# A change to a kernel

A Trainium2 kernel in raw Bass for eight cores. Each change is traced through the code before it is run; then its result is given, and at the end why.

## The inputs

From the reference program:

~~~python
kernel_name = 'mk_seq_preln_d1_jaxref_1024_cff915'
def setup_inputs(seed: int = 0):
    np.random.seed(seed)
    _w = jnp.asarray
    def _L0_attn_setup():
        import jax, jax.numpy as jnp
        import numpy as np
        B_SZ, T, D_MODEL, N_STATE = (4, 4096, 1024, 256)
        D_FF = (int(8 / 3 * D_MODEL) + 7) // 8 * 8
        EPS = 1e-06
        def _rmsnorm(x, w):
            rms = jnp.sqrt(jnp.mean(x * x, axis=-1, keepdims=True) + EPS)
            return x / rms * w
        key = jax.random.key(seed)
        ks = jax.random.split(key, 8)
        return {'x': jax.random.normal(ks[0], (B_SZ, T, D_MODEL), dtype=jnp.float32), 'log_lambda': jax.random.normal(ks[1], (N_STATE,), dtype=jnp.float32) * 0.5 + 3.0, 'B_w': jax.random.normal(ks[2], (N_STATE, D_MODEL), dtype=jnp.float32) / np.sqrt(D_MODEL), 'C_w': jax.random.normal(ks[3], (D_MODEL, N_STATE), dtype=jnp.float32) / np.sqrt(N_STATE), 'D_skip': jnp.zeros((D_MODEL,), dtype=jnp.float32), 'ssm_norm_w': jnp.ones((D_MODEL,), dtype=jnp.float32), 'ffn_norm_w': jnp.ones((D_MODEL,), dtype=jnp.float32), 'w1': jax.random.normal(ks[4], (D_FF, D_MODEL), dtype=jnp.float32) / np.sqrt(D_MODEL), 'w2': jax.random.normal(ks[5], (D_MODEL, D_FF), dtype=jnp.float32) / np.sqrt(D_FF), 'w3': jax.random.normal(ks[6], (D_FF, D_MODEL), dtype=jnp.float32) / np.sqrt(D_MODEL)}
    _L0_attn_in = _L0_attn_setup()
    def _L0_ffn_setup():
        import jax, jax.numpy as jnp
        import numpy as np
        EPS = 1e-05
        def rmsnorm(x):
            return x * jax.lax.rsqrt(jnp.mean(x * x, axis=-1, keepdims=True) + EPS)
        def act_quant(x):
            scale = 127.0 / jnp.clip(jnp.max(jnp.abs(x), axis=-1, keepdims=True), 1e-05)
            q = jnp.clip(jnp.round(x * scale), -128.0, 127.0) / scale
            return x + jax.lax.stop_gradient(q - x)
        def weight_quant(w):
            scale = 1.0 / jnp.clip(jnp.mean(jnp.abs(w)), 1e-05)
            q = jnp.clip(jnp.round(w * scale), -1.0, 1.0) / scale
            return w + jax.lax.stop_gradient(q - w)
        def bitlinear(x, w, b):
            xq = act_quant(rmsnorm(x))
            wq = weight_quant(w)
            return jnp.einsum('bsd,fd->bsf', xq, wq) + b
        key = jax.random.key(seed)
        k0, k1, k2 = jax.random.split(key, 3)
        B, S, D, F = (2, 8192, 1024, 4096)
        x = jax.random.normal(k0, (B, S, D), dtype=jnp.float32)
        w1 = jax.random.normal(k1, (F, D), dtype=jnp.float32) * (1.0 / np.sqrt(D))
        b1 = jnp.zeros((F,), dtype=jnp.float32)
        w2 = jax.random.normal(k2, (D, F), dtype=jnp.float32) * (1.0 / np.sqrt(F))
        b2 = jnp.zeros((D,), dtype=jnp.float32)
        return {'x': x, 'w1': w1, 'b1': b1, 'w2': w2, 'b2': b2}
    _L0_ffn_in = _L0_ffn_setup()
    _d = {
        "L0_attn_x": _L0_attn_in["x"],
        "L0_attn_log_lambda": _L0_attn_in["log_lambda"],
        "L0_attn_B_w": _L0_attn_in["B_w"],
        "L0_attn_C_w": _L0_attn_in["C_w"],
        "L0_attn_D_skip": _L0_attn_in["D_skip"],
        "L0_attn_ssm_norm_w": _L0_attn_in["ssm_norm_w"],
        "L0_attn_ffn_norm_w": _L0_attn_in["ffn_norm_w"],
        "L0_attn_w1": _L0_attn_in["w1"],
        "L0_attn_w2": _L0_attn_in["w2"],
        "L0_attn_w3": _L0_attn_in["w3"],
        "L0_ffn_w1": _L0_ffn_in["w1"],
        "L0_ffn_b1": _L0_ffn_in["b1"],
        "L0_ffn_w2": _L0_ffn_in["w2"],
        "L0_ffn_b2": _L0_ffn_in["b2"],
    }
    _x0 = _d["L0_attn_x"]
    _d["L0_attn_x"] = jax.random.normal(jax.random.fold_in(jax.random.key(seed), 1), (8, 4096, 1024), dtype=_x0.dtype)
    del _x0
    return _d
~~~

## The kernel

This version passes the check below. Parts that the changes do not touch are left out, as marked.

~~~python
import contextlib
import numpy as np
import concourse.bass as bass
import concourse.mybir as mybir
from concourse.bass_utils import run_bass_kernel_spmd
F32 = mybir.dt.float32
BF16 = mybir.dt.bfloat16
FP16 = mybir.dt.float16
FP8 = mybir.dt.float8e4
AF = mybir.ActivationFunctionType
ALU = mybir.AluOpType
AX = mybir.AxisListType
D = 1024
NST = 256
F1 = 2736
F2 = 4096
NC = D // 128
NF = 22
FSL = [(i * 128, min(128, F1 - i * 128)) for i in range(NF)]
GROUPS = [(0, 6), (6, 12), (12, 18), (18, 22)]
EPS_LN = 1e-5
EPS_S = 1e-6
EPS_BL = 1e-5
MAGIC = 12582912.0
HALF = 1536.0
PIECES = [(0, c * 128, j * 512) for c in range(8) for j in range(8)]
PIECES += [(1, c * 128, j * 512) for c in range(32) for j in range(2)]
NPC = len(PIECES)
NTQ = 2
class Waits:
    def __init__(self, e):
        self.e = e
        self.passed = {}
    def wait_ge(self, sem, value):
        if value > self.passed.get(sem.name, 0):
            self.passed[sem.name] = value
            self.e.wait_ge(sem, value)
def build(T=4096):
    TT = 256
    NT = T // TT
    NB = T // 128
    nc = bass.Bass("TRN2", target_bir_lowering=False)
    def dram(name, shape, dt, kind):
        return nc.dram_tensor(name, shape, dt, kind=kind)
# ... lines 45 to 59 left out
    out = dram("out", [T, D], F32, "ExternalOutput").ap()
    xqh = dram("xqh", [T, D], BF16, "Internal").ap()
    xoh = dram("xoh", [T, D], F32, "Internal").ap()
    f1h = dram("f1h", [D, F2], FP8, "Internal").ap()
    f2h = dram("f2h", [F2, D], FP8, "Internal").ap()
    FT = (f1T, f2T)
    FH = (f1h, f2h)
    rearr = lambda ap: ap.rearrange("(c p) t -> p c t", p=128)
    brow = lambda t, n: bass.AP(t, 0, [[0, 128], [1, n]])
    rows = lambda ap, k: ap[k * 128:(k + 1) * 128, :]
    es = contextlib.ExitStack()
    sem = lambda name: es.enter_context(nc.semaphore(name))
    sbA = lambda st, name, shape, dt: st.enter_context(nc.sbuf_tensor(name, shape, dt))
    psA = lambda name, shape: es.enter_context(nc.psum_tensor(name, shape, F32))
    IA = sbA(es, "IA", [128, NB], F32)
    SW = sbA(es, "SW", [128, 2], F32)
    NEGH = sbA(es, "NEGH", [128, 2], F32)
    NEG1 = sbA(es, "NEG1", [128, 1], F32)
    s1 = contextlib.ExitStack()
    w1sb = sbA(s1, "w1sb", [128, NC, F1], BF16)
    w3sb = sbA(s1, "w3sb", [128, NC, F1], BF16)
    ZT = sbA(s1, "ZT", [128, NC, TT], BF16)
    UT = sbA(s1, "UT", [128, NC, TT], BF16)
    bwsb = sbA(s1, "bwsb", [128, NC, NST], BF16)
    cwsb = sbA(s1, "cwsb", [128, 2, D], BF16)
    U = sbA(s1, "U", [128, D], BF16)
    Z = [sbA(s1, "Z%d" % b, [128, D], BF16) for b in range(2)]
    BUS = sbA(s1, "BUS", [128, 2, TT], F32)
    HSB = sbA(s1, "HSB", [128, 2, TT], BF16)
    GS = [sbA(s1, "GS%d" % i, [128, TT], BF16) for i in range(3)]
    GV = sbA(s1, "GV", [128, NF, TT], BF16)
    w2sb = sbA(s1, "w2sb", [128, NF, D], BF16)
    X = sbA(s1, "X", [128, 4, D], F32)
    Tb = [sbA(s1, "T%d" % b, [128, D], F32) for b in range(2)]
    Q = sbA(s1, "Q", [128, D], BF16)
    DP = sbA(s1, "DP", [128, D], F32)
    FNW = sbA(s1, "FNW", [128, D], F32)
    TQ = [sbA(s1, "TQ%d" % i, [128, 512], F32) for i in range(NTQ)]
    TM = sbA(s1, "TM", [128, 512], FP8)
    TO = [sbA(s1, "TO%d" % i, [128, 512], FP8) for i in range(2)]
    SUMS = sbA(s1, "SUMS", [128, NPC], F32)
    SM = sbA(s1, "SM", [128, 112], F32)
    spare = iter(range(0, 112, 2))
    def small(n):
        at = [next(spare) for _ in range((n + 1) // 2)][0]
        return SM[:, at:at + n]
    SUM2 = small(2)
    TH = small(4).rearrange("p (a b) -> p a b", a=2)
    LLS = small(2)
    SNWC = small(NC)
    STATE = small(2)
    STA, STE = [[small(12) for b in range(2)] for _ in range(2)]
    MVA, AR, AA, MVE = [[small(2) for b in range(2)] for _ in range(4)]
    NMA, MS, R3, NME, RE, MXE, GE = [[small(1) for b in range(2)] for _ in range(7)]
    ONES = TQ[0]
    s1.close()
    s2 = contextlib.ExitStack()
    f1q = sbA(s2, "f1q", [128, NC, F2], FP8)
# ... lines 118 to 120 left out
    XQT = [sbA(s2, "XQT%d" % i, [128, NC, 128], BF16) for i in range(3)]
    PRE = [sbA(s2, "PRE%d" % i, [128, 512], F32) for i in range(3)]
    SQJ = sbA(s2, "SQJ", [128, 512], BF16)
    MX8 = sbA(s2, "MX8", [128, 8], F32)
    MS8 = sbA(s2, "MS8", [128, 8], F32)
    SC = [sbA(s2, "SC%d" % i, [128, 1], F32) for i in range(2)]
    MR = sbA(s2, "MR", [128, 2], F32)
    R2 = sbA(s2, "R2", [128, 1], F32)
    G2 = sbA(s2, "G2", [128, 1], F32)
    IV = [sbA(s2, "IV%d" % i, [128, 1], F32) for i in range(2)]
    HQ = sbA(s2, "HQ", [128, F2], BF16)
    H = [sbA(s2, "H%d" % i, [128, F2], FP16) for i in range(2)]
    HQT = [sbA(s2, "HQT%d" % i, [128, F2 // 128, 128], BF16) for i in range(2)]
    XO = [sbA(s2, "XO%d" % i, [128, D], F32) for i in range(3)]
# ... lines 135 to 142 left out
    d_wg = [sem("d_wg%d" % g) for g in range(4)]
    d_w2 = [sem("d_w2%d" % h) for h in range(2)]
    d_x = [sem("d_x%d" % s) for s in range(4)]
    d_ut = sem("d_ut")
    d_zt = sem("d_zt")
    d_xo = [sem("d_xo%d" % s) for s in range(4)]
    d_xq = sem("d_xq")
    d_tq = [sem("d_tq%d" % i) for i in range(NTQ)]
    d_ts = [sem("d_ts%d" % i) for i in range(2)]
    a_set = sem("a_set")
    v_set = sem("v_set")
    g_set = sem("g_set")
    v_as = sem("v_as")
    v_w1, v_w2, v_w3, v_xr, v_z = [sem("v_" + k) for k in ("w1", "w2", "w3", "xr", "z")]
    v_sc = sem("v_sc")
# ... lines 158 to 163 left out
    v_tm = sem("v_tm")
    v_tn = sem("v_tn")
    v_th = sem("v_th")
    a_u, a_hs, a_si, a_sq, a_v, a_abs = [sem("a_" + k) for k in
                                         ("u", "hs", "si", "sq", "v", "abs")]
    p_bu, p_y, p_val, p_o, p_th = [sem("p_" + k) for k in
                                           ("bu", "y", "val", "o", "th")]
    g_a, g_r3, g_e1, g_e2 = [sem("g_" + k) for k in ("a", "r3", "e1", "e2")]
# ... lines 172 to 179 left out
    v_pre, v_hm, v_rd, v_xb, v_hf, v_hq, v_fin = [sem("v_" + k) for k in
                                                  ("pre", "hm", "rd", "xb", "hf", "hq", "fin")]
    a_h, a_hsq = sem("a_h"), sem("a_hsq")
    g_sc, g_c = sem("g_sc"), sem("g_c")
    NG = NF
    slot = lambda t, b: 2 * (t % 2) + b
    P1 = {t: range(32 * (t - 1), 32 * t) for t in range(1, 5)}
    P2 = {t: range(13 * (t - 5), min(13 * (t - 4), NPC)) for t in range(5, 15)}
    def piece(ap, i):
        _, r, c = PIECES[i]
        return ap[r:r + 128, c:c + 512]
    def sync_prog(e):
        q = Waits(e)
        def load_x(t, b):
            s = slot(t, b)
            if t >= 2:
                k = 2 * (t - 2) + b
                q.wait_ge(d_xo[s], 16 * (t // 2))
                q.wait_ge(v_es, 3 * (k + 1))
                q.wait_ge(a_v, k + 1)
            elif t == 1:
                q.wait_ge(a_set, NC)
            e.dma_start(out=X[:, s, :], in_=rows(x, 2 * t + b)).then_inc(d_x[s], 16)
        def store_xo(t, b):
            s = slot(t, b)
            q.wait_ge(v_ev, 2 * t + b + 1)
            e.dma_start(out=rows(xoh, 2 * t + b), in_=X[:, s, :]).then_inc(d_xo[s], 16)
        def store_xq(t, b):
            q.wait_ge(v_q, 2 * t + b + 1)
            e.dma_start(out=rows(xqh, 2 * t + b), in_=Q[:]).then_inc(d_xq, 16)
        def turn_u(t, b):
            q.wait_ge(a_u, 2 * t + b + 1)
            if t:
                q.wait_ge(p_bu, t)
            e.dma_start_transpose(out=UT[:, :, b * 128:(b + 1) * 128], in_=U[:]).then_inc(d_ut, 16)
        def turn_z(t, b):
            q.wait_ge(v_z, 2 * t + b + 1)
            if t:
                q.wait_ge(p_val, NG * t)
            e.dma_start_transpose(out=ZT[:, :, b * 128:(b + 1) * 128],
                                  in_=Z[b][:]).then_inc(d_zt, 16)
        for b in range(2):
            load_x(0, b)
        e.dma_start(out=X[:, 2:4, :], in_=rearr(bwT)).then_inc(d_bw, 16)
        for dst, src in ((SNWC[:], snwc), (LLS[:], ll), (DP[:], brow(dsk, D)),
                         (Tb[0][:], brow(snw, D)), (FNW[:], brow(fnw, D))):
            e.dma_start(out=dst, in_=src).then_inc(d_small, 16)
        for b in range(2):
# ... lines 228 to 230 left out
        for b in range(2):
            turn_z(0, b)
        for t in range(NT):
            for b in range(2):
                if t:
                    store_xo(t - 1, b)
                if t and t + 1 < NT:
                    load_x(t + 1, b)
            for b in range(2):
                if t:
                    store_xq(t - 1, b)
            if t == NT - 1:
                q.wait_ge(p_val, NG * NT)
                q.wait_ge(d_ts[0], 16 * (NPC // 2))
                q.wait_ge(d_ts[1], 16 * (NPC // 2))
                for g in range(8):
                    e.dma_start(out=f1q[:, :, g * 512:(g + 1) * 512],
                                in_=rearr(f1h)[:, :, g * 512:(g + 1) * 512]).then_inc(d_f1[g], 16)
            if t + 1 < NT:
                for b in range(2):
                    turn_u(t + 1, b)
                for b in range(2):
                    turn_z(t + 1, b)
        def turn_xq(i):
            q.wait_ge(d_xq, 16 * (i + 1))
            if i >= 3:
                q.wait_ge(p_m6, 8 * (i - 2))
            e.dma_start_transpose(out=XQT[i % 3][:], in_=rows(xqh, i)).then_inc(d_xqt[i % 3], 16)
        def load_xo(i):
            q.wait_ge(d_xo[i % 4], 16 * (i // 4 + 1))
            if i >= 3:
                q.wait_ge(d_out[i % 3], 16 * (i // 3))
            e.dma_start(out=XO[i % 3][:], in_=rows(xoh, i)).then_inc(d_x2[i % 3], 16)
        def turn_hq(i):
            q.wait_ge(v_hq, i + 1)
            if i >= 2:
                q.wait_ge(p_m7, 2 * (i - 1))
            e.dma_start_transpose(out=HQT[i % 2][:], in_=HQ[:]).then_inc(d_hqt, 16)
        def store_out(i):
            q.wait_ge(v_fin, 2 * (i + 1))
            e.dma_start(out=rows(out, i), in_=XO[i % 3][:]).then_inc(d_out[i % 3], 16)
        for i in range(2):
            turn_xq(i)
        e.dma_start(out=B1T[:], in_=brow(b1d, F2)).then_inc(d_b, 16)
        e.dma_start(out=B2T[:], in_=brow(b2d, D)).then_inc(d_b, 16)
        for b in range(2):
            store_xo(NT - 1, b)
        for g in range(4):
            e.dma_start(out=f2q[:, 8 * g:8 * (g + 1), :],
# ... lines 280 to 285 left out
        for b in range(2):
            store_xq(NT - 1, b)
        turn_hq(0)
        for i in range(NB):
# ... lines 290 to 298 left out
    def pool_prog(e):
        q = Waits(e)
        def group(g):
            f0, f1 = GROUPS[g]
            c0, c1 = f0 * 128, min(f1 * 128, F1)
            for w, wT in ((w1sb, w1T), (w3sb, w3T)):
                e.dma_start(out=w[:, :, c0:c1], in_=rearr(wT)[:, :, c0:c1]).then_inc(d_wg[g], 16)
        def stats_a(t, b):
# ... lines 307 to 319 left out
            q.wait_ge(g_a, 4 * k + 3)
            e.tensor_scalar(out=NMA[b][:], in0=MVA[b][:, 0:1], scalar1=AA[b][:, 0:1],
                            scalar2=-1.0, op0=ALU.mult, op1=ALU.mult).then_inc(g_a, 1)
        def stats_z(t, b):
            k = 2 * t + b
            q.wait_ge(a_sq, k + 1)
            if t:
                q.wait_ge(v_z, k - 1)
                q.wait_ge(g_r3, 2 * (k - 1))
            e.tensor_scalar(out=MS[b][:], in0=MS[b][:], scalar1=1.0, scalar2=EPS_S,
                            op0=ALU.mult, op1=ALU.add).then_inc(g_r3, 1)
            q.wait_ge(g_r3, 2 * k + 1)
            e.tensor_tensor(out=R3[b][:], in0=MS[b][:], in1=NEGH[:, 0:1],
                            op=ALU.pow).then_inc(g_r3, 1)
        def stats_e(t, b):
            k = 2 * t + b
            q.wait_ge(v_es, 3 * (k + 1))
            if t:
                q.wait_ge(a_v, k - 1)
                q.wait_ge(g_e2, 4 * (k - 1))
            e.tensor_scalar(out=NME[b][:], in0=MVE[b][:, 0:1], scalar1=-1.0, scalar2=0.0,
                            op0=ALU.mult, op1=ALU.add).then_inc(g_e1, 1)
            e.tensor_scalar(out=RE[b][:], in0=MVE[b][:, 1:2], scalar1=1.0 + EPS_BL,
                            scalar2=EPS_BL * EPS_LN, op0=ALU.mult, op1=ALU.add).then_inc(g_e1, 1)
            q.wait_ge(g_e1, 3 * k + 2)
            e.tensor_tensor(out=RE[b][:], in0=RE[b][:], in1=NEGH[:, 0:1],
                            op=ALU.pow).then_inc(g_e1, 1)
        def scale_e(t, b):
            k = 2 * t + b
            q.wait_ge(v_mx, k + 1)
            q.wait_ge(g_e1, 3 * (k + 1))
            if t:
                q.wait_ge(v_q1, k - 1)
            e.tensor_scalar(out=MXE[b][:], in0=MXE[b][:], scalar1=RE[b][:], scalar2=1e-5,
                            op0=ALU.mult, op1=ALU.max).then_inc(g_e2, 1)
            q.wait_ge(g_e2, 4 * k + 1)
            e.tensor_scalar(out=IA[:, k:k + 1], in0=MXE[b][:], scalar1=1.0 / 127.0, scalar2=0.0,
                            op0=ALU.mult, op1=ALU.add).then_inc(g_e2, 1)
            q.wait_ge(g_set, 3)
            e.tensor_tensor(out=GE[b][:], in0=MXE[b][:], in1=NEG1[:], op=ALU.pow).then_inc(g_e2, 1)
            q.wait_ge(g_e2, 4 * k + 3)
            e.tensor_scalar(out=GE[b][:], in0=GE[b][:], scalar1=RE[b][:], scalar2=127.0,
                            op0=ALU.mult, op1=ALU.mult).then_inc(g_e2, 1)
        def load_1(i):
            if i >= NTQ:
                q.wait_ge(a_abs, i - NTQ + 1)
            e.dma_start(out=TQ[i % NTQ][:], in_=piece(FT[PIECES[i][0]], i)).then_inc(
                d_tq[i % NTQ], 16)
        def load_2(i):
            if i >= NTQ:
                q.wait_ge(v_tn, i - NTQ + 1)
            else:
                q.wait_ge(p_th, 1)
            n = NPC + i
            e.dma_start(out=TQ[n % NTQ][:], in_=piece(FT[PIECES[i][0]], i)).then_inc(
                d_tq[n % NTQ], 16)
        def store_2(i):
            q.wait_ge(v_tn, i + 1)
            e.dma_start(out=piece(FH[PIECES[i][0]], i), in_=TO[i % 2][:]).then_inc(d_ts[i % 2], 16)
        e.memset(NEGH[:], -0.5).then_inc(g_set, 1)
        e.memset(SUMS[:], 0.0).then_inc(g_set, 1)
        e.memset(NEG1[:], -1.0).then_inc(g_set, 1)
# ... lines 382 to 392 left out
            stats_z(0, b)
        for h in range(2):
            e.dma_start(out=w2sb[:, 11 * h:11 * (h + 1), :],
                        in_=rearr(w2T)[:, 11 * h:11 * (h + 1), :]).then_inc(d_w2[h], 16)
        def pieces(t, n):
            for _ in range(n):
                if t in P1 and nxt[0] < P1[t].stop:
                    load_1(nxt[0])
                    nxt[0] += 1
                elif t in P2 and nxt[1] < P2[t].stop:
                    if nxt[1] >= NTQ:
                        store_2(nxt[1] - NTQ)
                    load_2(nxt[1])
                    nxt[1] += 1
        nxt = [0, 0]
        for t in range(NT):
            last = t + 1 == NT
            for fs in range(NF):
                if t in P1 or fs in (2, 6, 9):
                    pieces(t, 1)
                if t and fs == 0:
                    stats_e(t - 1, 1)
                if t and fs == 1:
                    scale_e(t - 1, 0)
                if t and fs == 5:
                    scale_e(t - 1, 1)
                if not last and fs == 4:
                    stats_a(t + 1, 0)
                if not last and fs == 8:
                    stats_a(t + 1, 1)
                if not last and fs == 19:
                    stats_z(t + 1, 0)
                if not last and fs == 21:
                    stats_z(t + 1, 1)
            pieces(t, 10)
            if t + 1 not in P2 and t in P2:
                for i in range(NPC - NTQ, NPC):
                    store_2(i)
            stats_e(t, 0)
        stats_e(NT - 1, 1)
        for b in range(2):
            scale_e(NT - 1, b)
        def scale_in(i):
            q.wait_ge(g_e2, 4 * (i + 1))
            q.wait_ge(v_th, 5)
            if i >= 2:
                q.wait_ge(v_pre, 8 * (i - 1))
            e.tensor_scalar(out=SC[i % 2][:], in0=IA[:, i:i + 1], scalar1=SW[:, 0:1], scalar2=1.0,
                            op0=ALU.mult, op1=ALU.mult).then_inc(g_sc, 1)
        def chain(i):
            n = 6 * i
            q.wait_ge(v_rd, 2 * (i + 1))
            e.tensor_scalar(out=R2[:], in0=MR[:, 1:2], scalar1=1.0 / F2, scalar2=EPS_BL,
                            op0=ALU.mult, op1=ALU.add).then_inc(g_c, 1)
            q.wait_ge(g_c, n + 1)
            e.tensor_tensor(out=R2[:], in0=R2[:], in1=NEGH[:, 0:1], op=ALU.pow).then_inc(g_c, 1)
            q.wait_ge(g_c, n + 2)
            e.tensor_scalar(out=MR[:, 0:1], in0=MR[:, 0:1], scalar1=R2[:], scalar2=1e-5,
                            op0=ALU.mult, op1=ALU.max).then_inc(g_c, 1)
            q.wait_ge(g_c, n + 3)
            if i:
                q.wait_ge(v_hf, i)
            e.tensor_tensor(out=G2[:], in0=MR[:, 0:1], in1=NEG1[:], op=ALU.pow).then_inc(g_c, 1)
            q.wait_ge(g_c, n + 4)
            e.tensor_scalar(out=G2[:], in0=G2[:], scalar1=R2[:], scalar2=127.0,
                            op0=ALU.mult, op1=ALU.mult).then_inc(g_c, 1)
            if i >= 2:
                q.wait_ge(v_fin, 2 * (i - 1))
            e.tensor_scalar(out=IV[i % 2][:], in0=MR[:, 0:1], scalar1=SW[:, 1:2],
                            scalar2=1.0 / 127.0, op0=ALU.mult, op1=ALU.mult).then_inc(g_c, 1)
        for i in range(2):
            scale_in(i)
        for i in range(NB):
            chain(i)
            if i + 2 < NB:
                scale_in(i + 2)
    def act_prog(e):
        q = Waits(e)
        q.wait_ge(d_small, 80)
        q.wait_ge(d_bw, 16)
        for c in range(NC):
            e.activation(out=bwsb[:, c, :], in_=X[:, 2:4, :].rearrange(
                "p a (c n) -> p (a c) n", c=4)[:, c, :], func=AF.Copy,
                scale=SNWC[:, c:c + 1]).then_inc(a_set, 1)
        e.activation(out=LLS[:], in_=LLS[:], func=AF.Sigmoid).then_inc(a_set, 1)
        def u(t, b):
            k = 2 * t + b
            q.wait_ge(g_a, 4 * (k + 1))
            if k:
                q.wait_ge(d_ut, 16 * k)
            e.activation(out=U[:], in_=X[:, slot(t, b), :], func=AF.Identity, bias=NMA[b][:],
                         scale=AA[b][:, 0:1]).then_inc(a_u, 1)
        def hs(t):
            q.wait_ge(v_sc, 3 * t + 2)
            if t:
                q.wait_ge(p_y, 2 * t)
            e.activation(out=HSB[:], in_=BUS[:], func=AF.Copy).then_inc(a_hs, 1)
        def square(t, b):
            k = 2 * t + b
            q.wait_ge(v_w3, k + 1)
            if t:
                q.wait_ge(d_zt, 32 * t)
                q.wait_ge(g_r3, 2 * (k - 1))
            e.activation(out=Z[b][:], in_=Tb[b][:], func=AF.Square, scale=1.0 / 32.0,
                         accum_out=MS[b][:]).then_inc(a_sq, 1)
        def silu(t, fs):
            n = NF * t + fs
            fsz = FSL[fs][1]
            q.wait_ge(p_val, n + 1)
            if n >= 3:
                q.wait_ge(v_gv, n - 2)
            e.activation(out=GS[n % 3][0:fsz, :], in_=psG[n % 3][0:fsz, 0:TT],
                         func=AF.Silu).then_inc(a_si, 1)
        def centre(t, b):
            k = 2 * t + b
            q.wait_ge(g_e1, 3 * k + 3)
            if t + 1 < NT:
                q.wait_ge(v_z, k + 3)
            e.activation(out=Tb[b][:], in_=X[:, slot(t, b), :], func=AF.Identity,
                         bias=NME[b][:], scale=1.0).then_inc(a_v, 1)
        def abs_pieces(t, n):
            for _ in range(n):
                if t in P1 and nxt[0] < P1[t].stop:
                    i = nxt[0]
                    q.wait_ge(d_tq[i % NTQ], 16 * (i // NTQ + 1))
                    q.wait_ge(g_set, 2)
                    if i:
                        q.wait_ge(a_abs, i)
                    e.activation(out=TQ[i % NTQ][:], in_=TQ[i % NTQ][:], func=AF.Abs,
                                 accum_out=SUMS[:, i:i + 1]).then_inc(a_abs, 1)
                    nxt[0] += 1
        for b in range(2):
            u(0, b)
        hs(0)
        for b in range(2):
            square(0, b)
        nxt = [0]
        for t in range(NT):
            last = t + 1 == NT
            for fs in range(NF):
                silu(t, fs)
                abs_pieces(t, 1)
                if t and fs == 2:
                    centre(t - 1, 1)
                if not last and fs == 8:
                    u(t + 1, 0)
                if not last and fs == 11:
                    u(t + 1, 1)
                if not last and fs == 16:
                    hs(t + 1)
                if not last and fs == 19:
                    square(t + 1, 0)
                if not last and fs == 21:
                    square(t + 1, 1)
            abs_pieces(t, 10)
            centre(t, 0)
        centre(NT - 1, 1)
        for i in range(NB):
            for g in range(8):
                n = 8 * i + g
                q.wait_ge(v_pre, n + 1)
                if i >= 2:
                    q.wait_ge(v_hq, i - 1)
                e.activation(out=H[i % 2][:, g * 512:(g + 1) * 512], in_=PRE[n % 3][:],
                             func=AF.Gelu).then_inc(a_h, 1)
                q.wait_ge(a_h, n + 1)
                if n:
                    q.wait_ge(a_hsq, n)
                if i:
                    q.wait_ge(v_rd, 2 * i)
                e.activation(out=SQJ[:], in_=H[i % 2][:, g * 512:(g + 1) * 512], func=AF.Square,
                             accum_out=MS8[:, g:g + 1]).then_inc(a_hsq, 1)
    def pe_prog(e):
        q = Waits(e)
        def bu(t):
            if t == 0:
                q.wait_ge(a_set, NC)
            else:
                q.wait_ge(v_sc, 3 * t - 1)
            if t == 6:
                q.wait_ge(v_th, 2)
            q.wait_ge(d_ut, 32 * (t + 1))
            for n in range(2):
                for c in range(NC):
                    mm = e.matmul(psBU[:, n * TT:(n + 1) * TT], bwsb[:, c, n * 128:(n + 1) * 128],
                                  UT[:, c, :], start=(c == 0), stop=(c == NC - 1))
            mm.then_inc(p_bu, 1)
        def y(t, b):
            if t == 0:
                q.wait_ge(d_cw, 16)
            q.wait_ge(a_hs, t + 1)
            if t >= 2:
                q.wait_ge(v_ev, 2 * (t - 2) + b + 1)
            for h in range(2):
                for n in range(2):
                    mm = e.matmul(psO[b][:, h * 512:(h + 1) * 512],
                                  HSB[:, n, b * 128:(b + 1) * 128],
                                  cwsb[:, n, h * 512:(h + 1) * 512], start=(n == 0), stop=(n == 1))
            mm.then_inc(p_y, 1)
        def gate_val(t, fs):
            n = NF * t + fs
            off, fsz = FSL[fs]
            if t == 0:
                for g in range(4):
                    if fs == GROUPS[g][0]:
                        q.wait_ge(d_wg[g], 32)
            q.wait_ge(d_zt, 32 * (t + 1))
            if n >= 3:
                q.wait_ge(v_gv, n - 2)
            for k, w in enumerate((w1sb, w3sb)):
                for c in range(NC):
                    mm = e.matmul(psG[n % 3][0:fsz, k * TT:(k + 1) * TT], w[:, c, off:off + fsz],
                                  ZT[:, c, :], start=(c == 0), stop=(c == NC - 1))
            mm.then_inc(p_val, 1)
# ... lines 607 to 625 left out
        for t in range(NT):
# ... lines 627 to 637 left out
            if t == 4:
                q.wait_ge(v_th, 2)
                e.matmul(psBU[:, 0:2], ONES[:, 0:128], SUM2[:], start=True,
                         stop=True).then_inc(p_th, 1)
        def up(i):
            q.wait_ge(d_xqt[i % 3], 16 * (i // 3 + 1))
            for g in range(8):
                n = 8 * i + g
                if i == 0:
                    q.wait_ge(d_f1[g], 16)
                    q.wait_ge(v_gv, NF * NT)
                if n >= 4:
                    q.wait_ge(v_pre, n - 3)
# ... lines 651 to 655 left out
        def dn(i):
            if i < 2:
                q.wait_ge(v_ev, 2 * (NT - 1) + i + 1)
            else:
                q.wait_ge(v_fin, 2 * (i - 1))
# ... lines 661 to 674 left out
    def dve_prog(e):
        q = Waits(e)
        def stats(t, b):
            k = 2 * t + b
            s = slot(t, b)
            q.wait_ge(d_x[s], 16 * (t // 2 + 1))
            if t:
                q.wait_ge(g_a, 4 * (k - 1))
                q.wait_ge(v_w2, k - 1)
                q.wait_ge(v_as, 3 * (k - 1))
            for h in range(2):
                e.bn_stats(out=STA[b][:, 6 * h:6 * h + 6], in_=X[:, s, h * 512:(h + 1) * 512]).then_inc(v_as, 1)
            q.wait_ge(v_as, 3 * k + 2)
            e.bn_aggr(out=MVA[b][:], in_=STA[b]).then_inc(v_as, 1)
        def skip_1(t, b):
            k = 2 * t + b
            q.wait_ge(g_a, 4 * (k + 1))
            q.wait_ge(v_set, 2)
            if t >= 2:
                q.wait_ge(v_q, k - 3)
            if t:
                q.wait_ge(v_z, k - 1)
            e.tensor_scalar(out=Tb[b][:], in0=DP[:], scalar1=AA[b][:, 0:1], scalar2=AA[b][:, 1:2],
                            op0=ALU.mult, op1=ALU.add).then_inc(v_w1, 1)
        def skip_2(t, b):
            k = 2 * t + b
            q.wait_ge(v_w1, k + 1)
            e.scalar_tensor_tensor(out=Tb[b][:], in0=X[:, slot(t, b), :], scalar=MVA[b][:, 0:1],
                                   in1=Tb[b][:], op0=ALU.subtract, op1=ALU.mult).then_inc(v_w2, 1)
        def scan(t):
            for n in range(2):
# ... lines 706 to 718 left out
        def add_y(t, b):
            k = 2 * t + b
            q.wait_ge(p_y, k + 1)
            q.wait_ge(v_w2, k + 1)
            e.tensor_tensor(out=Tb[b][:], in0=Tb[b][:], in1=psO[b][:], op=ALU.add).then_inc(v_w3, 1)
        def skip_x(t, b):
            k = 2 * t + b
            xs = X[:, slot(t, b), :]
            q.wait_ge(v_w3, k + 1)
            e.tensor_tensor(out=xs, in0=xs, in1=Tb[b][:], op=ALU.add).then_inc(v_xr, 1)
        def norm_z(t, b):
            k = 2 * t + b
            q.wait_ge(g_r3, 2 * (k + 1))
            q.wait_ge(d_small, 80)
            e.scalar_tensor_tensor(out=Z[b][:], in0=Tb[b][:], scalar=R3[b][:], in1=FNW[:],
                                   op0=ALU.mult, op1=ALU.mult).then_inc(v_z, 1)
        def gate_val(t, fs):
            n = NF * t + fs
            fsz = FSL[fs][1]
            q.wait_ge(a_si, n + 1)
            q.wait_ge(p_val, n + 1)
            if t:
                q.wait_ge(p_o, 2 * t)
            e.tensor_tensor(out=GV[0:fsz, fs, :], in0=GS[n % 3][0:fsz, :],
                            in1=psG[n % 3][0:fsz, TT:2 * TT], op=ALU.mult).then_inc(v_gv, 1)
        def add_out(t, b):
            k = 2 * t + b
            xs = X[:, slot(t, b), :]
            q.wait_ge(p_o, k + 1)
            q.wait_ge(v_xr, k + 1)
            e.tensor_tensor(out=xs, in0=xs, in1=psO[b][:], op=ALU.add).then_inc(v_ev, 1)
            q.wait_ge(v_ev, k + 1)
            if t:
                q.wait_ge(g_e1, 3 * (k - 1))
                q.wait_ge(v_es, 3 * (k - 1))
            for h in range(2):
                e.bn_stats(out=STE[b][:, 6 * h:6 * h + 6],
                           in_=X[:, slot(t, b), h * 512:(h + 1) * 512]).then_inc(v_es, 1)
            q.wait_ge(v_es, 3 * k + 2)
            e.bn_aggr(out=MVE[b][:], in_=STE[b]).then_inc(v_es, 1)
        def peak(t, b):
            k = 2 * t + b
            q.wait_ge(a_v, k + 1)
            if t:
                q.wait_ge(g_e2, 4 * (k - 1))
            e.tensor_reduce(out=MXE[b][:], in_=Tb[b][:], axis=AX.X, op=ALU.max,
                            apply_absolute_value=True).then_inc(v_mx, 1)
        def quant(t, b):
            k = 2 * t + b
            q.wait_ge(g_e2, 4 * (k + 1))
            e.tensor_scalar(out=Tb[b][:], in0=Tb[b][:], scalar1=GE[b][:], scalar2=MAGIC,
                            op0=ALU.mult, op1=ALU.add).then_inc(v_q1, 1)
            q.wait_ge(v_q1, k + 1)
            if k:
                q.wait_ge(d_xq, 16 * k)
            e.tensor_scalar(out=Q[:], in0=Tb[b][:], scalar1=-MAGIC, scalar2=None,
                            op0=ALU.add).then_inc(v_q, 1)
        def tern(t, n):
            for _ in range(n):
                if t in P2 and nxt[0] < P2[t].stop:
                    i = nxt[0]
                    wi = PIECES[i][0]
                    m = NPC + i
                    w = TQ[m % NTQ]
                    q.wait_ge(v_th, 5)
                    q.wait_ge(d_tq[m % NTQ], 16 * (m // NTQ + 1))
                    if i:
                        q.wait_ge(v_tn, i)
                    e.tensor_scalar(out=TM[:], in0=w[:], scalar1=TH[:, 0, wi:wi + 1], scalar2=None,
                                    op0=ALU.is_gt, saturate=False).then_inc(v_tm, 1)
                    q.wait_ge(v_tm, i + 1)
                    if i >= 2:
                        q.wait_ge(d_ts[i % 2], 16 * (i // 2))
                    e.scalar_tensor_tensor(out=TO[i % 2][:], in0=w[:], scalar=TH[:, 1, wi:wi + 1],
                                           in1=TM[:], op0=ALU.is_lt, op1=ALU.subtract,
                                           reverse1=True, saturate=False).then_inc(v_tn, 1)
                    nxt[0] += 1
        e.memset(STATE[:], 0.0).then_inc(v_set, 1)
        for b in range(2):
            stats(0, b)
        q.wait_ge(d_small, 80)
        e.tensor_tensor(out=DP[:], in0=DP[:], in1=Tb[0][:], op=ALU.mult).then_inc(v_set, 1)
        for b in range(2):
            skip_1(0, b)
# ... lines 803 to 807 left out
        for b in range(2):
            norm_z(0, b)
        nxt = [0]
        for t in range(NT):
            last = t + 1 == NT
            for fs in range(NF):
                gate_val(t, fs)
                if t and fs == 1:
                    peak(t - 1, 0)
                if t and fs == 3:
                    quant(t - 1, 0)
                if t and fs == 5:
                    peak(t - 1, 1)
                if t and fs == 7:
                    quant(t - 1, 1)
                if fs in (2, 6, 9):
                    tern(t, 1)
                if last:
                    continue
                if fs == 4:
                    stats(t + 1, 0)
                if fs == 8:
# ... lines 830 to 838 left out
                if fs == 20:
                    skip_x(t + 1, 0)
            if not last:
                norm_z(t + 1, 0)
                skip_x(t + 1, 1)
                norm_z(t + 1, 1)
            if t == 4:
                q.wait_ge(a_abs, NPC)
                e.tensor_reduce(out=SUM2[:], in_=SUMS[:].rearrange("p (a b) -> p a b", a=2),
                                axis=AX.X, op=ALU.add).then_inc(v_th, 1)
                e.memset(ONES[:, 0:128], 1.0).then_inc(v_th, 1)
            tern(t, 5)
            add_out(t, 0)
            tern(t, 5)
            add_out(t, 1)
            if t == 4:
                q.wait_ge(p_th, 1)
                e.tensor_scalar(out=SW[:], in0=psBU[:, 0:2], scalar1=1.0 / (D * F2), scalar2=1e-5,
                                op0=ALU.mult, op1=ALU.max).then_inc(v_th, 1)
                q.wait_ge(v_th, 3)
                e.tensor_scalar(out=TH[:, 0, :], in0=SW[:], scalar1=0.5, scalar2=None,
                                op0=ALU.mult).then_inc(v_th, 1)
                e.tensor_scalar(out=TH[:, 1, :], in0=SW[:], scalar1=-0.5, scalar2=None,
                                op0=ALU.mult).then_inc(v_th, 1)
        for b in range(2):
            peak(NT - 1, b)
        for b in range(2):
            quant(NT - 1, b)
        def pre(i, g):
            n = 8 * i + g
            q.wait_ge(p_m6, n + 1)
            q.wait_ge(g_sc, i + 1)
            q.wait_ge(d_b, 32)
            if n >= 3:
                q.wait_ge(a_h, n - 2)
            e.scalar_tensor_tensor(out=PRE[n % 3][:], in0=PS6[n % 4][:], scalar=SC[i % 2][:],
                                   in1=B1T[:, g * 512:(g + 1) * 512], op0=ALU.mult,
                                   op1=ALU.add).then_inc(v_pre, 1)
        def hmax(i, g):
            n = 8 * i + g
            q.wait_ge(a_h, n + 1)
            if i:
                q.wait_ge(v_rd, 2 * i)
            e.tensor_reduce(out=MX8[:, g:g + 1], in_=H[i % 2][:, g * 512:(g + 1) * 512], axis=AX.X,
                            op=ALU.max, apply_absolute_value=True).then_inc(v_hm, 1)
        def first(i):
            for g in range(8):
                pre(i, g)
                if g:
                    hmax(i, g - 1)
            hmax(i, 7)
            q.wait_ge(v_hm, 8 * (i + 1))
            q.wait_ge(a_hsq, 8 * (i + 1))
            if i:
                q.wait_ge(g_c, 6 * i)
            e.tensor_reduce(out=MR[:, 0:1], in_=MX8[:], axis=AX.X, op=ALU.max).then_inc(v_rd, 1)
            e.tensor_reduce(out=MR[:, 1:2], in_=MS8[:], axis=AX.X, op=ALU.add).then_inc(v_rd, 1)
        def quant_h(i):
            q.wait_ge(g_c, 6 * i + 5)
            e.tensor_scalar(out=H[i % 2][:], in0=H[i % 2][:], scalar1=G2[:], scalar2=HALF,
                            op0=ALU.mult, op1=ALU.add).then_inc(v_hf, 1)
            q.wait_ge(v_hf, i + 1)
            if i:
                q.wait_ge(d_hqt, 16 * i)
            e.tensor_scalar(out=HQ[:], in0=H[i % 2][:], scalar1=-HALF, scalar2=None,
                            op0=ALU.add).then_inc(v_hq, 1)
        def skip_b(i):
            q.wait_ge(d_x2[i % 3], 16 * (i // 3 + 1))
            e.tensor_tensor(out=XO[i % 3][:], in0=XO[i % 3][:], in1=B2T[:],
                            op=ALU.add).then_inc(v_xb, 1)
        def final(i):
            q.wait_ge(v_xb, i + 1)
            q.wait_ge(g_c, 6 * (i + 1))
            for h in range(2):
                hs = slice(h * 512, (h + 1) * 512)
                q.wait_ge(p_m7, 2 * i + h + 1)
                e.scalar_tensor_tensor(out=XO[i % 3][:, hs], in0=psO[i % 2][:, hs],
                                       scalar=IV[i % 2][:], in1=XO[i % 3][:, hs], op0=ALU.mult,
                                       op1=ALU.add).then_inc(v_fin, 1)
# ... lines 918 to 957 left out
def kernel(**inputs):
    x = np.asarray(inputs["L0_attn_x"], dtype=np.float32)
    B = x.shape[0]
# ... lines 961 to 971 left out
~~~

## The check

Each version is built for the chip and then run in the instruction-level simulator with its race detector on. The run must end, and the outputs must be finite and agree with the reference within bounds. A version can fail by a data race, a semaphore race, a deadlock, NaN or inf, wrong values, a read of memory that it has not written, or a refusal by the build. The simulator fills memory that was never written with NaN and refuses most reads of bytes that still belong to an earlier tile.

## Change 1, to the kernel above

~~~diff
--- before.py
+++ after.py
@@ -26,7 +26,7 @@
 PIECES = [(0, c * 128, j * 512) for c in range(8) for j in range(8)]
 PIECES += [(1, c * 128, j * 512) for c in range(32) for j in range(2)]
 NPC = len(PIECES)
-NTQ = 2
+NTQ = 4
 class Waits:
     def __init__(self, e):
         self.e = e
@@ -82,8 +82,6 @@
     UT = sbA(s1, "UT", [128, NC, TT], BF16)
     bwsb = sbA(s1, "bwsb", [128, NC, NST], BF16)
     cwsb = sbA(s1, "cwsb", [128, 2, D], BF16)
-    U = sbA(s1, "U", [128, D], BF16)
-    Z = [sbA(s1, "Z%d" % b, [128, D], BF16) for b in range(2)]
     BUS = sbA(s1, "BUS", [128, 2, TT], F32)
     HSB = sbA(s1, "HSB", [128, 2, TT], BF16)
     GS = [sbA(s1, "GS%d" % i, [128, TT], BF16) for i in range(3)]
@@ -91,7 +89,7 @@
     w2sb = sbA(s1, "w2sb", [128, NF, D], BF16)
     X = sbA(s1, "X", [128, 4, D], F32)
     Tb = [sbA(s1, "T%d" % b, [128, D], F32) for b in range(2)]
-    Q = sbA(s1, "Q", [128, D], BF16)
+    R = [sbA(s1, "R%d" % b, [128, D], BF16) for b in range(2)]
     DP = sbA(s1, "DP", [128, D], F32)
     FNW = sbA(s1, "FNW", [128, D], F32)
     TQ = [sbA(s1, "TQ%d" % i, [128, 512], F32) for i in range(NTQ)]
@@ -146,8 +144,9 @@
     d_ut = sem("d_ut")
     d_zt = sem("d_zt")
     d_xo = [sem("d_xo%d" % s) for s in range(4)]
-    d_xq = sem("d_xq")
+    d_xq = [sem("d_xq%d" % b) for b in range(2)]
     d_tq = [sem("d_tq%d" % i) for i in range(NTQ)]
+    d_tw = [sem("d_tw%d" % i) for i in range(NTQ)]
     d_ts = [sem("d_ts%d" % i) for i in range(2)]
     a_set = sem("a_set")
     v_set = sem("v_set")
@@ -185,6 +184,8 @@
     slot = lambda t, b: 2 * (t % 2) + b
     P1 = {t: range(32 * (t - 1), 32 * t) for t in range(1, 5)}
     P2 = {t: range(13 * (t - 5), min(13 * (t - 4), NPC)) for t in range(5, 15)}
+    P2_FIRST = min(P2)
+    TERN = (2, 6, 9, 14, 16, 17)
     def piece(ap, i):
         _, r, c = PIECES[i]
         return ap[r:r + 128, c:c + 512]
@@ -206,18 +207,18 @@
             e.dma_start(out=rows(xoh, 2 * t + b), in_=X[:, s, :]).then_inc(d_xo[s], 16)
         def store_xq(t, b):
             q.wait_ge(v_q, 2 * t + b + 1)
-            e.dma_start(out=rows(xqh, 2 * t + b), in_=Q[:]).then_inc(d_xq, 16)
+            e.dma_start(out=rows(xqh, 2 * t + b), in_=R[b][:]).then_inc(d_xq[b], 16)
         def turn_u(t, b):
             q.wait_ge(a_u, 2 * t + b + 1)
             if t:
                 q.wait_ge(p_bu, t)
-            e.dma_start_transpose(out=UT[:, :, b * 128:(b + 1) * 128], in_=U[:]).then_inc(d_ut, 16)
+            e.dma_start_transpose(out=UT[:, :, b * 128:(b + 1) * 128], in_=R[b][:]).then_inc(d_ut, 16)
         def turn_z(t, b):
             q.wait_ge(v_z, 2 * t + b + 1)
             if t:
                 q.wait_ge(p_val, NG * t)
             e.dma_start_transpose(out=ZT[:, :, b * 128:(b + 1) * 128],
-                                  in_=Z[b][:]).then_inc(d_zt, 16)
+                                  in_=R[b][:]).then_inc(d_zt, 16)
         for b in range(2):
             load_x(0, b)
         e.dma_start(out=X[:, 2:4, :], in_=rearr(bwT)).then_inc(d_bw, 16)
@@ -252,7 +253,7 @@
                 for b in range(2):
                     turn_z(t + 1, b)
         def turn_xq(i):
-            q.wait_ge(d_xq, 16 * (i + 1))
+            q.wait_ge(d_xq[i % 2], 16 * (i // 2 + 1))
             if i >= 3:
                 q.wait_ge(p_m6, 8 * (i - 2))
             e.dma_start_transpose(out=XQT[i % 3][:], in_=rows(xqh, i)).then_inc(d_xqt[i % 3], 16)
@@ -360,19 +361,11 @@
             q.wait_ge(g_e2, 4 * k + 3)
             e.tensor_scalar(out=GE[b][:], in0=GE[b][:], scalar1=RE[b][:], scalar2=127.0,
                             op0=ALU.mult, op1=ALU.mult).then_inc(g_e2, 1)
-        def load_1(i):
-            if i >= NTQ:
-                q.wait_ge(a_abs, i - NTQ + 1)
+        def load_2(i):
+            if i < NTQ:
+                q.wait_ge(p_th, 1)
             e.dma_start(out=TQ[i % NTQ][:], in_=piece(FT[PIECES[i][0]], i)).then_inc(
-                d_tq[i % NTQ], 16)
-        def load_2(i):
-            if i >= NTQ:
-                q.wait_ge(v_tn, i - NTQ + 1)
-            else:
-                q.wait_ge(p_th, 1)
-            n = NPC + i
-            e.dma_start(out=TQ[n % NTQ][:], in_=piece(FT[PIECES[i][0]], i)).then_inc(
-                d_tq[n % NTQ], 16)
+                d_tw[i % NTQ], 16)
         def store_2(i):
             q.wait_ge(v_tn, i + 1)
             e.dma_start(out=piece(FH[PIECES[i][0]], i), in_=TO[i % 2][:]).then_inc(d_ts[i % 2], 16)
@@ -396,20 +389,16 @@
                         in_=rearr(w2T)[:, 11 * h:11 * (h + 1), :]).then_inc(d_w2[h], 16)
         def pieces(t, n):
             for _ in range(n):
-                if t in P1 and nxt[0] < P1[t].stop:
-                    load_1(nxt[0])
+                if t in P2 and nxt[0] < P2[t].stop:
+                    i = nxt[0]
+                    store_2(i)
+                    if i + NTQ < NPC:
+                        load_2(i + NTQ)
                     nxt[0] += 1
-                elif t in P2 and nxt[1] < P2[t].stop:
-                    if nxt[1] >= NTQ:
-                        store_2(nxt[1] - NTQ)
-                    load_2(nxt[1])
-                    nxt[1] += 1
-        nxt = [0, 0]
+        nxt = [0]
         for t in range(NT):
             last = t + 1 == NT
             for fs in range(NF):
-                if t in P1 or fs in (2, 6, 9):
-                    pieces(t, 1)
                 if t and fs == 0:
                     stats_e(t - 1, 1)
                 if t and fs == 1:
@@ -424,14 +413,16 @@
                     stats_z(t + 1, 0)
                 if not last and fs == 21:
                     stats_z(t + 1, 1)
-            pieces(t, 10)
-            if t + 1 not in P2 and t in P2:
-                for i in range(NPC - NTQ, NPC):
-                    store_2(i)
+                if fs in TERN:
+                    pieces(t, 1)
+            pieces(t, 3)
             stats_e(t, 0)
+            pieces(t, 4)
+            if t + 1 == P2_FIRST:
+                for i in range(NTQ):
+                    load_2(i)
+        scale_e(NT - 1, 0)
         stats_e(NT - 1, 1)
-        for b in range(2):
-            scale_e(NT - 1, b)
         def scale_in(i):
             q.wait_ge(g_e2, 4 * (i + 1))
             q.wait_ge(v_th, 5)
@@ -462,6 +453,7 @@
                             scalar2=1.0 / 127.0, op0=ALU.mult, op1=ALU.mult).then_inc(g_c, 1)
         for i in range(2):
             scale_in(i)
+        scale_e(NT - 1, 1)
         for i in range(NB):
             chain(i)
             if i + 2 < NB:
@@ -478,9 +470,11 @@
         def u(t, b):
             k = 2 * t + b
             q.wait_ge(g_a, 4 * (k + 1))
-            if k:
-                q.wait_ge(d_ut, 16 * k)
-            e.activation(out=U[:], in_=X[:, slot(t, b), :], func=AF.Identity, bias=NMA[b][:],
+            if t == 1:
+                q.wait_ge(d_zt, 32)
+            elif t > 1:
+                q.wait_ge(d_xq[b], 16 * (t - 1))
+            e.activation(out=R[b][:], in_=X[:, slot(t, b), :], func=AF.Identity, bias=NMA[b][:],
                          scale=AA[b][:, 0:1]).then_inc(a_u, 1)
         def hs(t):
             q.wait_ge(v_sc, 3 * t + 2)
@@ -490,10 +484,10 @@
         def square(t, b):
             k = 2 * t + b
             q.wait_ge(v_w3, k + 1)
-            if t:
-                q.wait_ge(d_zt, 32 * t)
+            q.wait_ge(d_ut, 32 * (t + 1))
+            if t:
                 q.wait_ge(g_r3, 2 * (k - 1))
-            e.activation(out=Z[b][:], in_=Tb[b][:], func=AF.Square, scale=1.0 / 32.0,
+            e.activation(out=R[b][:], in_=Tb[b][:], func=AF.Square, scale=1.0 / 32.0,
                          accum_out=MS[b][:]).then_inc(a_sq, 1)
         def silu(t, fs):
             n = NF * t + fs
@@ -510,16 +504,20 @@
                 q.wait_ge(v_z, k + 3)
             e.activation(out=Tb[b][:], in_=X[:, slot(t, b), :], func=AF.Identity,
                          bias=NME[b][:], scale=1.0).then_inc(a_v, 1)
+        def load_abs(i):
+            e.dma_start(out=TQ[i % NTQ][:], in_=piece(FT[PIECES[i][0]], i)).then_inc(
+                d_tq[i % NTQ], 16)
         def abs_pieces(t, n):
             for _ in range(n):
                 if t in P1 and nxt[0] < P1[t].stop:
                     i = nxt[0]
                     q.wait_ge(d_tq[i % NTQ], 16 * (i // NTQ + 1))
                     q.wait_ge(g_set, 2)
-                    if i:
-                        q.wait_ge(a_abs, i)
                     e.activation(out=TQ[i % NTQ][:], in_=TQ[i % NTQ][:], func=AF.Abs,
                                  accum_out=SUMS[:, i:i + 1]).then_inc(a_abs, 1)
+                    if i and i - 1 + NTQ < NPC:
+                        q.wait_ge(a_abs, i)
+                        load_abs(i - 1 + NTQ)
                     nxt[0] += 1
         for b in range(2):
             u(0, b)
@@ -531,7 +529,8 @@
             last = t + 1 == NT
             for fs in range(NF):
                 silu(t, fs)
-                abs_pieces(t, 1)
+                if fs not in (2, 8, 11, 16, 19, 21):
+                    abs_pieces(t, 1)
                 if t and fs == 2:
                     centre(t - 1, 1)
                 if not last and fs == 8:
@@ -544,7 +543,10 @@
                     square(t + 1, 0)
                 if not last and fs == 21:
                     square(t + 1, 1)
-            abs_pieces(t, 10)
+            if t == 0:
+                for i in range(NTQ):
+                    load_abs(i)
+            abs_pieces(t, 16)
             centre(t, 0)
         centre(NT - 1, 1)
         for i in range(NB):
@@ -730,7 +732,7 @@
             k = 2 * t + b
             q.wait_ge(g_r3, 2 * (k + 1))
             q.wait_ge(d_small, 80)
-            e.scalar_tensor_tensor(out=Z[b][:], in0=Tb[b][:], scalar=R3[b][:], in1=FNW[:],
+            e.scalar_tensor_tensor(out=R[b][:], in0=Tb[b][:], scalar=R3[b][:], in1=FNW[:],
                                    op0=ALU.mult, op1=ALU.mult).then_inc(v_z, 1)
         def gate_val(t, fs):
             n = NF * t + fs
@@ -769,19 +771,20 @@
             e.tensor_scalar(out=Tb[b][:], in0=Tb[b][:], scalar1=GE[b][:], scalar2=MAGIC,
                             op0=ALU.mult, op1=ALU.add).then_inc(v_q1, 1)
             q.wait_ge(v_q1, k + 1)
-            if k:
-                q.wait_ge(d_xq, 16 * k)
-            e.tensor_scalar(out=Q[:], in0=Tb[b][:], scalar1=-MAGIC, scalar2=None,
+            if t + 1 < NT:
+                q.wait_ge(d_zt, 32 * (t + 2))
+            else:
+                q.wait_ge(d_xq[b], 16 * t)
+            e.tensor_scalar(out=R[b][:], in0=Tb[b][:], scalar1=-MAGIC, scalar2=None,
                             op0=ALU.add).then_inc(v_q, 1)
         def tern(t, n):
             for _ in range(n):
                 if t in P2 and nxt[0] < P2[t].stop:
                     i = nxt[0]
                     wi = PIECES[i][0]
-                    m = NPC + i
-                    w = TQ[m % NTQ]
+                    w = TQ[i % NTQ]
                     q.wait_ge(v_th, 5)
-                    q.wait_ge(d_tq[m % NTQ], 16 * (m // NTQ + 1))
+                    q.wait_ge(d_tw[i % NTQ], 16 * (i // NTQ + 1))
                     if i:
                         q.wait_ge(v_tn, i)
                     e.tensor_scalar(out=TM[:], in0=w[:], scalar1=TH[:, 0, wi:wi + 1], scalar2=None,
@@ -820,7 +823,7 @@
                     peak(t - 1, 1)
                 if t and fs == 7:
                     quant(t - 1, 1)
-                if fs in (2, 6, 9):
+                if fs in TERN:
                     tern(t, 1)
                 if last:
                     continue
@@ -847,9 +850,12 @@
                 e.tensor_reduce(out=SUM2[:], in_=SUMS[:].rearrange("p (a b) -> p a b", a=2),
                                 axis=AX.X, op=ALU.add).then_inc(v_th, 1)
                 e.memset(ONES[:, 0:128], 1.0).then_inc(v_th, 1)
-            tern(t, 5)
+            tern(t, 3)
             add_out(t, 0)
-            tern(t, 5)
+            if last:
+                peak(t, 0)
+                quant(t, 0)
+            tern(t, 4)
             add_out(t, 1)
             if t == 4:
                 q.wait_ge(p_th, 1)
@@ -860,10 +866,6 @@
                                 op0=ALU.mult).then_inc(v_th, 1)
                 e.tensor_scalar(out=TH[:, 1, :], in0=SW[:], scalar1=-0.5, scalar2=None,
                                 op0=ALU.mult).then_inc(v_th, 1)
-        for b in range(2):
-            peak(NT - 1, b)
-        for b in range(2):
-            quant(NT - 1, b)
         def pre(i, g):
             n = 8 * i + g
             q.wait_ge(p_m6, n + 1)
@@ -884,6 +886,10 @@
         def first(i):
             for g in range(8):
                 pre(i, g)
+                if i == 0 and g == 2:
+                    peak(NT - 1, 1)
+                if i == 0 and g == 4:
+                    quant(NT - 1, 1)
                 if g:
                     hmax(i, g - 1)
             hmax(i, 7)
~~~

### Trace

1. Hunks in order.
- `NTQ` 2→4: `TQ`, `d_tq`.
- `U`, `Z`, `Q` go; `R[2]` bf16 comes.
- `d_xq` becomes two semaphores; `d_tw[4]` is new; `P2_FIRST`, `TERN` are new.
- sync: `store_xq`, `turn_u`, `turn_z`, `turn_xq` use `R[b]`, `d_xq[b]`.
- pool: `load_1` goes; `load_2` uses `d_tw`; `pieces` stores, then loads; the counts change; `scale_e(NT-1, ·)` moves.
- act: `u` and `square` write `R[b]` with new waits; `load_abs` is issued here; the `a_abs` wait moves.
- dve: `norm_z` and `quant` write `R[b]`; `tern` uses `d_tw`; peak and quant of the last block move, partly into `first(0)`.

2. Space. Removed per partition: U 2048, Z 4096, Q 2048, in all 8192 bytes. Added: R 4096, two TQ 4096, also 8192. The s1 total is unchanged, so the limit is not approached any closer. Semaphores grow by seven (1 + 2 + 4); the printed names stay below the 256 on the core, of which some are reserved.

3. The phase-2 overlay shifts, since tensors after `cwsb` move down by 6144 bytes. Offsets within s1: w1sb and w3sb end at 87552, ZT 91648, UT 95744, bwsb 99840, cwsb 103936, BUS 105984, HSB 107008, GS 108544, GV 119808, w2sb 164864, X 181248, Tb 189440, R 193536. Lines 118 to 120 are left out; with f2q, B1T and B2T at the shapes their uses show, HQ sits near 99.5–107.7K, H[0] to 115.9K, H[1] to 124K, HQT to 140.5K, XO to 152.8K. Can a late `quant(NT-1, 1)` collide with these? X, Tb and R lie above them all. New overlap pairs are HQ with BUS/HSB/GS0 and H[0] with GS/GV. GS and GV: the first Gelu waits `v_pre`, `pre` waits `p_m6`, and `up(0)` waits `v_gv, NF * NT`; the matmuls reading GV precede `up` on TensorE, where the Trainium skill's TensorE page says matmuls complete in program order. HSB, and BUS as `hs` reads it, were consumed before `p_y`, which `add_y` awaited; the DVE copy of BUS into STATE precedes the `v_gv` increments that `up(0)` waits for. HQT and XO over w2sb come after `store_xo(NT-1, b)`, which waits `v_ev`, so all `p_o` are past.

4. Life of `R[b]`. Per block: `u(t)` → `turn_u` → `square(t)` → `norm_z(t)` → `turn_z` → `quant(t-1)` → `store_xq` → `u(t+1)`.
- t=0: `u(0)` finds R fresh. `square(0)` waits `d_ut, 32`, both transposes. `norm_z(0)` waits `g_r3`, which follows `a_sq`.
- t=1: `u(1)` waits `d_zt, 32`, so both z(0) transposes have read R. `square(1)` waits `d_ut, 64`.
- `quant(0, b)` in loop 1 waits `d_zt, 32 * 2` = 64: z(1) is out.
- t=2: `u(2, b)` waits `d_xq[b], 16`: store 0 is done.
- Middle, t=9: `u` waits 128 = eight stores, t 0 to 7. Correct.
- Last: `quant(14)` waits `d_zt, 512` = 16 blocks × 32; `quant(15)` waits `d_xq[b], 240` = 15 stores.
The removed `d_zt` wait in `square` is covered through `u`.

5. Is any of those waits ambiguous between two DMAs? The Trainium skill's DMA page warns that intermediate values of a shared semaphore say nothing. The new `d_zt` and `d_ut` waits ask for totals of both issued transposes. Each `d_xq[b]` has one store in flight, because `u(t+2, b)` waits the earlier store before the chain reaches the next. `turn_xq(31)` wants `d_xq[1]` at 256 = 16 stores.

6. Can `u` block in a cycle? ACT at fs 8 of loop t runs `u(t+1, 0)`, needing `store_xq(t-1, 0)`, hence `quant(t-1, 0)` at DVE fs 3, which needs pool `scale_e` at fs 1. `u(t+1, 1)` at fs 11 needs DVE fs 7 and pool fs 5. ACT has already issued silu 8 and 11 by then, so DVE is fed. Sync reaches `store_xq(t-1, b)` after `load_x(t+1, b)`, which needs `a_v` from centre at ACT fs 2. Every edge points backwards.

7. First pass over weights. `load_abs(0..3)` issues at the end of ACT's t=0. At i=1: `abs(1)` is issued, `a_abs` ≥ 1 is awaited, then `load_abs(4)` overwrites TQ[0], read by piece 0. i=5: piece 8 into TQ[0] after `a_abs` 5, so piece 4 is finished. i=124 loads 127; at i=125 the bound 128 stops it. `d_tq[3]` ends at 32 × 16, and piece 127 waits 16*(31+1) = 512. Per t there are 16 fs slots plus 16 = 32, matching `P1`. The dropped wait before `abs(i)` guarded nothing shared: slots and SUMS columns differ. A plain DMA from the ACT queue is allowed.

8. `ONES = TQ[0]`: the memset comes after `a_abs, NPC`; the matmul raises `p_th`; `load_2(0..3)` waits `p_th, 1` at the end of pool's t=4. Readers and writers of all four slots are thus ordered.

9. Second pass. `tern` per t: 6 + 3 + 4 = 13 on both engines. `tern(0)` waits `d_tw[0]` 16. Pool `store_2(0)` waits `v_tn, 1`, then `load_2(4)` into TQ[0]: its unguarded form is closed by that wait. i=60: store after `v_tn` 61, load 64; `tern(64)` waits 16*17 = 272, matching load 64 being the seventeenth in slot 0. i=123 loads 127; later ones only store. t=14 takes 11. `d_ts` reaches 64 × 16 each, as sync awaits. `tern(i)` needs store i-2, always earlier in pool order.

10. Pool pieces now block on the matching tern; does DVE meanwhile need a later pool item? At fs 2, 6, 9 pool has already run `scale_e` (fs 1, 5) and `stats_a` (fs 4, 8). At 14, 16, 17 pool's next item is `stats_z` at 19, needed on DVE only by `norm_z` after the loop. Parts of DVE's fs 8 to 20 are left out, but the printed waits there, those of `tern` apart, need from pool only `g_a`, already given. After the loop, pool `pieces(t, 3)`, `stats_e(t, 0)`, `pieces(t, 4)` mirrors DVE's tern 3, add_out, tern 4. No loop.

11. Tail. DVE runs `add_out(15, 0)`, then `peak(15, 0)` on `a_v` 31; ACT `centre(15, 0)` needs `g_e1` 93 from `stats_e(15, 0)`, already queued. Pool `scale_e(15, 0)` gives `g_e2` 124 for the quant. Then `add_out(15, 1)`, `stats_e(15, 1)`, `centre(15, 1)`, `a_v` 32. Pool does `scale_in(0)` and `scale_in(1)` before `scale_e(15, 1)`, so `pre(0, 0..2)` has `g_sc`. `peak(15, 1)` raises `v_mx` 32, `scale_e` gives 128, and `quant(15, 1)` proceeds after `pre(0, 4)`; that needs `p_m6` 5, while `up` needs only `v_pre` 1 there. Sync's `store_xq(15, 1)` waits `v_q` 32; B1T, B2T, f1q and XQT are issued before it. Lines 280 to 285 are left out and are not judged.

12. Weighing. The riskiest access is the triple use of `R[b]`, above all `quant` writing over z while its transpose may read it; `q.wait_ge(d_zt, 32 * (t + 2))` closes it. The second is `load_2` without its own wait, closed by `store_2`. No fault remains in the printed lines, so the forecast is that the version should pass.

Verdict before the run: it passes the check (chance of passing: 88 in 100).

### Result

The version passed the check. It also gave the right result on a Trainium2 chip.

## Why change 1 passed

A near version failed with a data race:

~~~text
RaceCondition: Single-core race (core 0)
WRITE(H0) without proper synchronization with prior op READ(R1) that updates d_xq1 to 256, but this WRITE only waited on d_xq1 >= 240. The prior op is SDMA packets on HWDGE queue of SP (qSPDynamicHW) engines 0,1,2,3,4,5,6,7,8,9,10,11,12,13,14,15 (#184 on engine 0).
Prior Instruction I-22549 :  SP DMACopy out=[dt.bfloat16@xqh_set+4063232:[[1024, 128], [1, 1024]]] in=[dt.bfloat16@R1_set:[[1024, 128], [1, 1024]]] queue=qSPDynamicHW mode=Copy oob_is_err=True cce_op=AluOpType.bypass single_packet=False ant_dge_precooked=True  update:S[d_xq1]+=16
[cut]
~~~

From that version to this one:

~~~diff
--- before.py
+++ after.py
@@ -83,5 +83,4 @@
     bwsb = sbA(s1, "bwsb", [128, NC, NST], BF16)
     cwsb = sbA(s1, "cwsb", [128, 2, D], BF16)
-    R = [sbA(s1, "R%d" % b, [128, D], BF16) for b in range(2)]
     BUS = sbA(s1, "BUS", [128, 2, TT], F32)
     HSB = sbA(s1, "HSB", [128, 2, TT], BF16)
@@ -91,4 +90,5 @@
     X = sbA(s1, "X", [128, 4, D], F32)
     Tb = [sbA(s1, "T%d" % b, [128, D], F32) for b in range(2)]
+    R = [sbA(s1, "R%d" % b, [128, D], BF16) for b in range(2)]
     DP = sbA(s1, "DP", [128, D], F32)
     FNW = sbA(s1, "FNW", [128, D], F32)
~~~

The weakest place is where `R` lies. Its last use is late: `quant(NT - 1, 1)` now sits inside `first(0)` after `pre(0, 4)`, and `store_xq(15, 1)` reads `R[1]` afterwards, while `H[0]` is already in use.

No printed wait holds the early writers of `H[0]` for that store. Only address keeps them apart: with `R` declared after `Tb`, it occupies 189440 to 193536. Phase 2 ends near 152.7K, taking the shapes of tensors on unprinted lines from their uses.

The near version declares `R` after `cwsb`, so `R[1]` spans 105984 to 108032 and overlaps the start of `H[0]`, near 107.6K. Its message names READ(R1), which updates `d_xq1` to 256; the output offset 4063232 is row 3968, so this is `store_xq(15, 1)`. WRITE(H0) had waited only for 240, the wait `quant(15, 1)` makes on DVE. The writer is likely `quant_h(0)`; its instruction is cut off. The two versions differ only in the `R` line.

The rule comes from code and message: overlapping bytes need the store known complete before a compute engine rewrites them. In the earlier passing kernel `Q`, also after `Tb`, lay above phase 2.

The trace in hindsight. The forecast was right. Step 3 decided it: "X, Tb and R lie above them all". Step 12 instead ranked `quant` over z as riskiest; no run tests that line alone.

Step 3 is also false in "New overlap pairs are HQ with BUS/HSB/GS0 and H[0] with GS/GV". Before the change GS lay at 113152 to 114688 and GV from 114688, already under `H[0]` (about 107.6K to 115.8K). New instead is `H[1]` with `w2sb`, which now starts at 119808, formerly 125952. Its shift of 6144 bytes for all tensors after `cwsb` is also too wide: it holds as far as `Tb`, `DP` and `FNW` move by 4096, and the tensors after `TQ` do not move.

Step 3 rested on shapes from left-out lines; steps 10 and 11 met left-out lines too. The pass settles the tail order and the new pool blocking for the simulator; the chip run gave right values.

To carry over. When a change moves a buffer's last use into a phase whose tensors overlay the same memory, work out the byte ranges of both layouts, because the declaration's place can be the only thing separating a pending DMA read from a later write.
